# A change to a kernel

A Trainium2 kernel in Tile. Each change is traced through the code before it is run; then its result is given, and at the end why.

## The inputs

From the reference program:

~~~python
kernel_name = 'mk_perceiver_d2_seqx_r4_b8f390'
~~~

The reference program's inputs, by name, type and shape:

~~~text
x: float32 [16, 64, 256]
ctx_1024: float32 [16, 1601, 256]
mask_BxS_ik1: int32 [16, 64]
L0_xattn_Wq: float32 [256, 256]
L0_xattn_bq: float32 [256]
L0_xattn_Wk: float32 [256, 256]
L0_xattn_bk: float32 [256]
L0_xattn_Wv: float32 [256, 256]
L0_xattn_bv: float32 [256]
L0_xattn_Wfc: float32 [256, 256]
L0_xattn_bfc: float32 [256]
L0_attn_W_DQ: float32 [128, 16]
L0_attn_W_UQ: float32 [16, 128]
L0_attn_W_DKV: float32 [256, 16]
L0_attn_W_UKV: float32 [32, 256]
L0_attn_W_QR: float32 [64, 16]
L0_attn_W_KR: float32 [64, 16]
L0_attn_W_O: float32 [16, 16]
L0_attn_q_norm_w: float32 [16]
L0_attn_k_norm_w: float32 [16]
L0_ffn_tile_sigs: float32 [8, 32]
L0_ffn_W: float32 [8, 256, 256]
L0_ffn_b: float32 [8, 256]
L1_xattn_Wq: float32 [256, 256]
L1_xattn_bq: float32 [256]
L1_xattn_Wk: float32 [256, 256]
L1_xattn_bk: float32 [256]
L1_xattn_Wv: float32 [256, 256]
L1_xattn_bv: float32 [256]
L1_attn_W_in: float32 [2056, 256]
L1_attn_conv_w: float32 [512, 1, 4]
L1_attn_conv_b: float32 [512]
L1_attn_A_log: float32 [8, 64]
L1_attn_D: float32 [8]
L1_attn_dt_bias: float32 [8]
L1_attn_W_out: float32 [256, 512]
L1_ffn_gate_w: float32 [64, 256]
L1_ffn_gate_bias: float32 [64]
L1_ffn_We_gate: float32 [64, 256, 128]
L1_ffn_We_up: float32 [64, 256, 128]
L1_ffn_We_down: float32 [64, 128, 256]
L1_ffn_Ws_gate: float32 [256, 128]
L1_ffn_Ws_up: float32 [256, 128]
L1_ffn_Ws_down: float32 [128, 256]
~~~

## The kernel

This version passes the check below. Parts that the changes do not touch are left out, as marked.

~~~python
import math
from contextlib import ExitStack
import numpy as np
import concourse.bass as bass
import concourse.tile as tile
from concourse import mybir
from concourse._compat import with_exitstack
F32 = mybir.dt.float32
I32 = mybir.dt.int32
U32 = mybir.dt.uint32
AF = mybir.ActivationFunctionType
ALU = mybir.AluOpType
AX = mybir.AxisListType
PSUM = bass.MemoryType.PSUM
P = 128
B, S, D = 16, 64, 256
NTOK = B * S
NG = NTOK // P
SK = 1601
KC = 12
KMAIN = KC * P
KREM = SK - KMAIN
H, HD = 16, 16
NT_FFN = 8
NL = 6
NH, DS = 8, 64
DI = 512
E, F, TOPK = 64, 128, 8
CAP = 192
NBLK = 6
NQUAD = E // 4
QROWS = NBLK * P
NSLOT = NQUAD * QROWS
NOSLOT = 1 << 14
DX = D + 2 * TOPK
NAHEAD, NPE = 5, 4
BIG = 3.0e38
EPS_RMS = 1.1920929e-07
_COLS = {}
def _layout(parts):
    at = 0
    for name, width in parts:
        _COLS[name] = (at, width)
        at += width
    return at
NCONST = _layout(
# ... lines 47 to 70 left out
    def put(name, a):
        at, width = _COLS[name]
        c[: a.shape[0], at : at + width] = a.reshape(a.shape[0], width)
# ... lines 74 to 113 left out
def _bc(ap, axis, n):
    v = ap.unsqueeze(axis)
    shape = list(v.shape)
    shape[axis] = n
    return v.to_broadcast(shape)
@with_exitstack
def perceiver_kernel(ctx: ExitStack, tc: tile.TileContext, a: dict, consts: bass.AP, out: bass.AP):
    nc = tc.nc
    V, A, G, T = nc.vector, nc.scalar, nc.gpsimd, nc.tensor
    cst = ctx.enter_context(tc.tile_pool(name="cst", bufs=1))
    small = ctx.enter_context(tc.tile_pool(name="small", bufs=4))
    ct = cst.tile([P, NCONST1], F32, name="ct")
    nc.sync.dma_start(out=ct, in_=consts[:, 0:NCONST1])
    def const(name, rows=P):
        at, width = _COLS[name]
        return ct[:rows, at : at + width]
    def const2(name):
        at, width = _COLS[name]
        return ct2[:, at - NCONST2 : at - NCONST2 + width]
    ident = const("ident")
    dram = ctx.enter_context(tc.tile_pool(name="dram", bufs=1, space=bass.MemoryType.DRAM))
    xbuf = dram.tile([NSLOT, DX], F32, name="xbuf")
    ybuf = dram.tile([NTOK * TOPK, D], F32, name="ybuf")
    x = cst.tile([P, NG, D], F32, name="x")
    nc.scalar.dma_start(out=x, in_=a["x"].rearrange("b s d -> (b s) d").rearrange("(g p) d -> p g d", p=P))
    neghalf = cst.tile([P, 32], F32, name="neghalf")
    G.memset(neghalf, -0.5)
    ones = cst.tile([1, P], F32, name="ones")
    G.memset(ones, 1.0)
    zero = cst.tile([P, DX // 2], F32, name="zero")
# ... lines 144 to 146 left out
    def clear(lo, hi):
        nc.sync.dma_start(out=xbuf0[:, 2 * lo : 2 * hi, :], in_=_bc(zero, 1, 2 * (hi - lo)))
        lo, hi = (n * NTOK * TOPK // NSLOT for n in (lo, hi))
        nc.sync.dma_start(out=ybuf0[:, 2 * lo : 2 * hi, :], in_=_bc(zero[:, 0 : D // 2], 1, 2 * (hi - lo)))
    flip = [0]
    def evac(dst, src):
        flip[0] ^= 1
        if flip[0]:
            V.tensor_copy(dst, src)
        else:
            A.copy(dst, src)
    def layernorm(src, name, xn, parted=False):
        st = small.tile([P, 6], F32, tag="ln_st", name=f"st_{name}")
        V.bn_stats(st, src)
        mv = small.tile([P, 2], F32, tag="ln_mv", name=f"mv_{name}")
        V.bn_aggr(mv, st)
        ve = small.tile([P, 1], F32, tag="ln_ve", name=f"ve_{name}")
        V.tensor_scalar(ve, mv[:, 1:2], 1e-5, None, ALU.add)
        rs = small.tile([P, 1], F32, tag="ln_rs", name=f"rs_{name}")
        G.tensor_tensor(rs, ve, neghalf[:, 0:1], ALU.pow)
        if parted:
            src, to = src.rearrange("p (k c) -> p k c", c=2), xn.rearrange("p (c k) -> p k c", c=2)
        else:
            to = xn
        V.tensor_scalar(to, src, mv[:, 0:1], rs, ALU.subtract, ALU.mult)
        return xn
    ps_b = ctx.enter_context(tc.tile_pool(name="ps_b", bufs=8, space=PSUM))
    def psb(shape, name):
        return ps_b.tile(shape, F32, tag="b", name=name)
    pst = psm = psb
    def drive(*kinds):
        now, holder = 0.0, None
        state = [{"limit": limit, "todo": list(makers), "active": []} for limit, makers in kinds]
        while True:
            for k in state:
                while k["todo"] and sum(not c["tail"] for c in k["active"]) < k["limit"]:
                    k["active"].append({"gen": k["todo"].pop(0)(), "at": now, "want": False, "tail": False, "of": k["active"]})
            active = [c for k in state for c in k["active"]]
            if not active:
                return
            free = [c for c in active if not c["want"] or holder in (None, id(c))]
            c = next((c for c in free if c["at"] <= now), None) or min(free, key=lambda c: c["at"])
            now = max(now, c["at"])
            if c["want"]:
                holder, c["want"] = id(c), False
# ... lines 192 to 196 left out
            now += cost
            c["at"] = now + gap
            c["want"] = sign == "want"
            c["tail"] = c["tail"] or sign == "tail"
# ... lines 201 to 203 left out
    sw = {"done": 0, "routed": 0}
    segd = dram.tile([NG * NH, (NL + 1) * P], F32, name="segd")
    def until(test):
        while not test():
            yield 0, 0.5
    def inlet(g, tile1, tile2):
        yield from until(lambda: "winT" in sw)
        xnT, winT = sw["xnT"], sw["winT"]
        tk = slice(g * P, (g + 1) * P)
        xn = layernorm(x[:, g, :], f"ss{g}", tile1([P, D], f"xn_ss{g}"))
        yield 0, 2.8
        pt = pst([P, 2, P], f"psx_ss{g}")
        for c in range(2):
            T.transpose(pt[:, c, :], xn[:, c * P : (c + 1) * P], ident)
        evac(xnT[:, :, tk], pt)
        yield 0.3, 0.6
        pm = psm([P, 4, P], f"ps_xi_{g}")
        for j in range(4):
            for c in range(2):
                T.matmul(pm[:, j, :], lhsT=winT[:, c, j, :], rhs=xnT[:, c, tk], start=c == 0, stop=c == 1)
        xp = sw["xps"][g % 2]
        A.copy(xp[:, :, :, 3 : S + 3], pm.rearrange("p j (b t) -> p j b t", b=2))
        pm = psm([P, NH], f"ps_dt_{g}")
        for c in range(2):
            T.matmul(pm, lhsT=xnT[:, c, tk], rhs=sw["wdtT"][:, c, :], start=c == 0, stop=c == 1)
        V.tensor_tensor(sw["dtr"][:, g, :], pm, sw["dtb"], ALU.add)
        xc = tile2([P, 4, 2, S], f"xc_{g}")
        for j in range(4):
            A.activation(xc[:, j, :, :], xp[:, j, :, 0:S], AF.Identity, bias=sw["cbh"][:, j : j + 1], scale=sw["cwh"][:, j, 0:1])
        for j in range(4):
            for k in range(1, 4):
                V.scalar_tensor_tensor(xc[:, j, :, :], xp[:, j, :, k : k + S], sw["cwh"][:, j, k : k + 1], xc[:, j, :, :], ALU.mult, ALU.add)
        xcf = xc.rearrange("p j b t -> p (j b t)")
        th = tile2([P, 512], f"xth_{g}")
        A.activation(th, xcf, AF.Tanh)
        V.scalar_tensor_tensor(xcf, th, 1.0, xcf, ALU.add, ALU.mult)
        yield 2.2, 5.5
        pt = pst([P, 4, P], f"ps_xt_{g}")
        for j in range(4):
            T.transpose(pt[:, j, :], xcf[:, j * P : (j + 1) * P], ident)
        evac(sw["xtok"][:, g, :], pt.rearrange("p j k -> p (j k)"))
        sw["done"] += 1
        yield 0.55, 0
    def sums(lo, hi):
        yield from until(lambda: sw["done"] >= hi)
        dv = sw["dtr"][:, lo:hi, :].rearrange("p g n -> p (g n)")
        n = (hi - lo) * NH
        def sp(name):
            return sw["pool"].tile([P, n], F32, tag=f"sp_{name}", name=f"sp_{name}_{lo}")
# ... lines 253 to 273 left out
        sg = sw["pool"].tile([n, (NL + 1) * P], F32, tag="sg", name=f"sg_{lo}")
# ... lines 275 to 281 left out
    with ExitStack() as p1:
        w1 = p1.enter_context(tc.tile_pool(name="w1", bufs=1))
        wrk = p1.enter_context(tc.tile_pool(name="wk", bufs=2))
        even = ExitStack()
        cxa = even.enter_context(tc.tile_pool(name="cxa", bufs=2, side="right"))
        setup = p1.enter_context(ExitStack())
        stg = setup.enter_context(tc.tile_pool(name="stg", bufs=4))
        cxb = []
        def tile1(shape, name):
            return wrk.tile(shape, F32, tag="k", bufs=14, name=name)
        def tile2(shape, name):
            return wrk.tile(shape, F32, tag="d", bufs=9, name=name)
        cns, cTs = {}, {}
        def load_ctx(b):
            if b >= B:
                return
            if b in (0, 1, 5, 6, 9, 12, 13):
                cn = cxa.tile([P, KC + 1, D], F32, tag="cn", name=f"cn_{b}")
            else:
                cn = cxb[0].tile([P, KC + 1, D], F32, tag="cn", bufs=3, name=f"cn_{b}")
            nc.sync.dma_start(out=cn[:, 0:KC, :], in_=a["ctx_1024"][b, 0:KMAIN, :].rearrange("(p c) d -> p c d", c=KC))
            nc.sync.dma_start(out=cn[0:KREM, KC, :], in_=a["ctx_1024"][b, KMAIN:SK, :])
            cns[b] = cn
        def turn_ctx(b):
            cn = cns[b]
            cT = (cxb[0] if b // 2 % 2 else cxa).tile([P, 2, SK], F32, tag="cT", bufs=2, name=f"cT_{b}")
            cTs[b] = cT
            for q in range(KC // 4):
                for c in range(2):
                    ps = pst([P, 4, P], f"psc_{b}_{c}_{q}")
                    for j in range(4):
                        T.transpose(ps[:, j, :], cn[:, 4 * q + j, c * P : (c + 1) * P], ident)
                    evac(cT[:, c, q * 512 : (q + 1) * 512], ps.rearrange("p j k -> p (j k)"))
                    yield 0.55, 0
            ps = pst([P, 2, KREM], f"psr_{b}")
            for c in range(2):
                T.transpose(ps[:, c, :], cn[0:KREM, KC, c * P : (c + 1) * P], ident[0:KREM, 0:KREM])
            evac(cT[:, :, KMAIN:SK], ps)
            yield 0.2, 0
        rows = stg.tile([28, P], F32, tag="rows", bufs=1, name="rows")
        at = [0]
        where = {}
        def add_rows(name, src):
            n = src.shape[0]
            nc.scalar.dma_start(out=rows[at[0] : at[0] + n, :], in_=src)
            where[name] = at[0]
            at[0] += n
        for name in ("L0_xattn_bq", "L0_xattn_bk", "L0_xattn_bv", "L1_xattn_bq", "L1_xattn_bk", "L1_attn_conv_b"):
            add_rows(name, a[name].rearrange("(r p) -> r p", p=P))
        add_rows("L1_attn_A_log", a["L1_attn_A_log"].rearrange("(r n) s -> r (n s)", n=2))
        for name in ("L0_attn_q_norm_w", "L0_attn_k_norm_w"):
            src = a[name]
            nc.scalar.dma_start(
                out=rows[at[0] : at[0] + 1, :].rearrange("r (h d) -> r h d", d=HD),
                in_=_bc(src.unsqueeze(0), 1, 8),
            )
            where[name] = at[0]
            at[0] += 1
        nrow = at[0]
        ps = pst([P, 28], "ps_rows")
        T.transpose(ps[:, 0:nrow], rows[0:nrow, :], ident[0:nrow, 0:nrow])
        cols = cst.tile([P, 28], F32, name="cols")
        V.tensor_copy(cols[:, 0:nrow], ps[:, 0:nrow])
        def col(name, j=0, n=1):
            return cols[:, where[name] + j : where[name] + j + n]
        mi = stg.tile([NG, P], I32, tag="mi", bufs=1, name="mi")
        nc.scalar.dma_start(out=mi, in_=a["mask_BxS_ik1"].rearrange("b s -> (b s)").rearrange("(g p) -> g p", p=P))
        mf = stg.tile([NG, P], F32, tag="mf", bufs=1, name="mf")
# ... lines 350 to 352 left out
        scl0 = cst.tile([P, NG], F32, name="scl0")
        V.tensor_scalar(scl0, ps, 1.0 / 16.0, None, ALU.mult)
        scl1 = cst.tile([P, NG], F32, name="scl1")
        G.memset(scl1, 1.0 / 16.0)
        def load_w(name, pool=stg, tag="wl"):
            t = pool.tile([P, 2, D], F32, tag=tag, name=f"w_{name}")
            nc.sync.dma_start(out=t, in_=a[name].rearrange("(c p) d -> p c d", p=P))
            return t
        def transposed(w, name):
            o = stg.tile([P, 2, D], F32, tag="wT", bufs=2, name=f"wT_{name}")
            for c in range(2):
                pt = pst([P, 2, P], f"pswT_{name}_{c}")
                for r in range(2):
                    T.transpose(pt[:, r, :], w[:, r, c * P : (c + 1) * P], ident)
                evac(o[:, c, :], pt.rearrange("p r k -> p (r k)"))
            return o
        def product(lhs, rhs, name):
            o = w1.tile([P, 2, D], F32, tag=f"pr_{name}", name=f"pr_{name}")
            pm = psm([P, 2, D], f"pspr_{name}")
            for c in range(2):
                for k in range(2):
                    T.matmul(pm[:, c, :], lhsT=lhs[:, k, c * P : (c + 1) * P], rhs=rhs[:, k, :], start=k == 0, stop=k == 1)
            evac(o, pm)
            return o
        def vecs(lhs, rhs_cols, name):
            o = w1.tile([P, 2], F32, tag=f"vc_{name}", name=f"vc_{name}")
            pm = psm([P, 2], f"psvc_{name}")
            for c in range(2):
                for k in range(2):
                    T.matmul(pm[:, c : c + 1], lhsT=lhs[:, k, c * P : (c + 1) * P], rhs=rhs_cols[:, k : k + 1], start=k == 0, stop=k == 1)
            V.tensor_copy(o, pm)
            return o
        def dot_all(u, v, name):
            o = w1.tile([P, 1], F32, tag=f"dt_{name}", name=f"dt_{name}")
            ub = stg.tile([P, 2, P], F32, tag="ub", bufs=1, name=f"ub_{name}")
            V.tensor_copy(ub, _bc(u, 2, P))
            pm = psm([P, 1], f"psdt_{name}")
            for k in range(2):
                T.matmul(pm, lhsT=ub[:, k, :], rhs=v[:, k : k + 1], start=k == 0, stop=k == 1)
            V.tensor_copy(o, pm)
            return o
# ... lines 394 to 397 left out
        bfc = stg.tile([1, D], F32, tag="brow", bufs=1, name="bfc")
# ... lines 399 to 405 left out
        bvb = stg.tile([P, 2, P], F32, tag="ub", bufs=1, name="bvb")
# ... lines 407 to 410 left out
        T.matmul(pm, lhsT=ones, rhs=bfc, start=False, stop=True)
        m0 = w1.tile([P, D], F32, name="m0")
        V.tensor_copy(m0, pm)
        wts = {"a": (A0, bA0, u0, s0, M0, m0)}
        def load_L1():
            wq, wk = (load_w(f"L1_xattn_{n}") for n in ("Wq", "Wk"))
            M1 = load_w("L1_xattn_Wv", w1, "L1v")
            m1 = w1.tile([P, D], F32, name="m1")
# ... lines 419 to 429 left out
            yield 2.0, 0
            wts["b"] = (A1, bA1, u1, s1, M1, m1)
        def cross(g, lay):
            Aw, bA, u, s, M, m = wts[lay]
            scl = (scl0 if lay == "a" else scl1)[:, g : g + 1]
            nm = f"{lay}_{g}"
            xs = x[:, g, :]
            xn = layernorm(xs, f"xa{nm}", tile1([P, D], f"xn_{nm}"))
# ... lines 438 to 452 left out
            cc = small.tile([P, 1], F32, tag="cc", name=f"cc_{nm}")
            V.tensor_tensor(cc, pc, s, ALU.add)
            yield 1.3, 0.2, "want"
            mx4 = small.tile([P, 4], F32, tag="mx4", name=f"mx4_{nm}")
            scs, pas = [], []
            for j in range(4):
# ... lines 459 to 469 left out
                V.reduce_max(mx4[:, j : j + 1], sc, AX.X)
                scs.append(sc)
                if j < 3:
                    yield 1.75, 0
            mx = small.tile([P, 1], F32, tag="mx", name=f"mx_{nm}")
            V.reduce_max(mx, mx4, AX.X)
            tot = small.tile([P, 1], F32, tag="tot", name=f"tot_{nm}")
            V.tensor_tensor(tot, mx, cc, ALU.add)
            off = small.tile([P, 1], F32, tag="off", name=f"off_{nm}")
            V.tensor_scalar(off, cc, tot, scl, ALU.subtract, ALU.mult)
            sm4 = small.tile([P, 4], F32, tag="sm4", name=f"sm4_{nm}")
            for j in range(4):
                n = min(512, SK - 512 * j)
                pa = tile2([P, n], f"pa_{nm}_{j}")
                A.activation(pa, scs[j], AF.Exp, bias=off, scale=scl, accum_out=sm4[:, j : j + 1])
                pas.append(pa)
            yield 0.3, 2.0, "free"
            sm = small.tile([P, 1], F32, tag="sm", name=f"sm_{nm}")
            V.reduce_sum(sm, sm4, AX.X)
            ri = small.tile([P, 1], F32, tag="ri", name=f"ri_{nm}")
# ... lines 490 to 492 left out
            def turn(j):
                n = min(512, SK - 512 * j)
                k = (n + P - 1) // P
                pt = pst([min(n, P), k, P], f"pspa_{nm}_{j}")
                for i in range(k):
                    T.transpose(pt[:, i, :], pas[j][:, i * P : min(n, (i + 1) * P)], ident)
                paT = tile2([min(n, P), k, P], f"paT_{nm}_{j}")
                evac(paT, pt)
                paTs[j] = paT
            def weigh(j, i):
                k, r = 4 * j + i, P if j < 3 else KREM
                for b in range(2):
                    T.matmul(
                        po[b * 64 : (b + 1) * 64, :],
                        lhsT=paTs[j][:, i, b * 64 : (b + 1) * 64],
                        rhs=cns[2 * g + b][0:r, k, :],
                        start=k == 0,
                        stop=k == KC,
                    )
# ... lines 512 to 519 left out
                        yield 1.05, 0
                yield 1.05, 0
                if j < 2:
                    turn(j + 2)
                    yield 0.5, 0
            weigh(3, 0)
            yield 0.5, 0.6
            o = tile1([P, D], f"o_{nm}")
            A.activation(o, po, AF.Copy, scale=ri)
            pt = pst([P, 2, P], f"poT_{nm}")
            for c in range(2):
                T.transpose(pt[:, c, :], o[:, c * P : (c + 1) * P], ident)
            oT = tile1([P, 2, P], f"oT_{nm}")
# ... lines 533 to 539 left out
        def turned(xn, name):
            ps = psb([P, 2, P], f"psx_{name}")
            for c in range(2):
                T.transpose(ps[:, c, :], xn[:, c * P : (c + 1) * P], ident)
            dst = tile1([P, 2, P], f"xnT_{name}")
            evac(dst, ps)
            return dst
        def rep(src, k, n, name):
            o = stg.tile([k, 8, n], F32, tag="rep", bufs=4, name=f"rep_{name}")
            V.tensor_copy(o, _bc(src, 1, 8))
            return o.rearrange("k h n -> k (h n)")
        def load_mla():
            bd = const("bd")
            dq = stg.tile([P, HD], F32, tag="dq", bufs=1, name="dq")
            nc.scalar.dma_start(out=dq, in_=a["L0_attn_W_DQ"])
            uq = stg.tile([HD, P], F32, tag="uq", bufs=1, name="uq")
            nc.scalar.dma_start(out=uq, in_=a["L0_attn_W_UQ"])
            dkv = stg.tile([P, 2, HD], F32, tag="dkv", bufs=1, name="dkv")
            nc.scalar.dma_start(out=dkv, in_=a["L0_attn_W_DKV"].rearrange("(c p) d -> p c d", p=P))
            ukv = stg.tile([2 * HD, 2 * P], F32, tag="ukv", bufs=1, name="ukv")
            nc.scalar.dma_start(out=ukv, in_=a["L0_attn_W_UKV"])
            qr = stg.tile([64, HD], F32, tag="qr", bufs=1, name="qr")
            nc.scalar.dma_start(out=qr, in_=a["L0_attn_W_QR"])
            kr = stg.tile([64, HD], F32, tag="kr", bufs=1, name="kr")
            nc.scalar.dma_start(out=kr, in_=a["L0_attn_W_KR"])
            wo = stg.tile([HD, HD], F32, tag="wo", bufs=1, name="wo")
            nc.scalar.dma_start(out=wo, in_=a["L0_attn_W_O"])
            nw = stg.tile([P, 2, 8, HD], F32, tag="nw", bufs=1, name="nw")
# ... lines 568 to 570 left out
            yield 0, 0
            pt = pst([P, 128], "ps_mla")
            T.transpose(pt[:, 0:16], uq, ident[0:16, 0:16])
            for c in range(2):
                T.transpose(pt[:, 16 + 32 * c : 48 + 32 * c], ukv[:, c * P : (c + 1) * P], ident[0:32, 0:32])
            T.transpose(pt[0:HD, 80:96], wo, ident[0:16, 0:16])
            ut = stg.tile([P, 80], F32, tag="ut", bufs=1, name="ut")
            V.tensor_copy(ut, pt[:, 0:80])
            woT = stg.tile([HD, HD], F32, tag="woT", bufs=1, name="woT")
# ... lines 580 to 582 left out
            wqk = w1.tile([P, 3, P], F32, name="wqk")
            wvo = w1.tile([P, P], F32, name="wvo")
            wkr = w1.tile([P, P], F32, name="wkr")
# ... lines 586 to 602 left out
            avT = stg.tile([HD, HD], F32, tag="avT", bufs=1, name="avT")
# ... lines 604 to 608 left out
            vbs = [w1.tile([P, 2, 4, 34], F32, name=f"vb{i}") for i in range(4)]
            for vb in vbs:
                V.tensor_copy(vb[:, :, :, 32:34], _bc(_bc(const("nsel"), 1, 4), 1, 2))
            wts["m"] = (wqk, wvo, wkr, vbs)
            yield 0.3, 0
        def mla(g):
            wqk, wvo, wkr, vbs = wts["m"]
            xs = x[:, g, :]
            xn = layernorm(xs, f"ml{g}", tile1([P, D], f"xn_ml{g}"))
# ... lines 618 to 620 left out
            pqs = []
            sq = tile2([P, 2, 2 * P], f"msq_{g}")
            for c in range(2):
                pq = psm([P, 3 * P], f"mq_{g}_{c}")
# ... lines 625 to 627 left out
            ms = small.tile([P, 32], F32, tag="mms", name=f"mms_{g}")
            V.reduce_sum(ms, sq.rearrange("p c (n d) -> p (c n) d", d=HD), AX.X)
            me = small.tile([P, 32], F32, tag="mme", name=f"mme_{g}")
            V.tensor_scalar(me, ms, 1.0 / HD, EPS_RMS, ALU.mult, ALU.add)
            rr = small.tile([P, 32], F32, tag="mrr", name=f"mrr_{g}")
            V.tensor_scalar(rr.bitcast(I32), me.bitcast(I32), -0.5, 1597463007.0, ALU.mult, ALU.add)
            for i in range(4):
                t = small.tile([P, 32], F32, tag="mt", name=f"mt_{g}_{i}")
# ... lines 636 to 695 left out
            for i in range(2):
# ... lines 697 to 704 left out
                mx = small.tile([P, 8], F32, tag="mmx", name=f"mmx_{g}_{i}")
# ... lines 706 to 731 left out
            ri = small.tile([P, 8, 2], F32, tag="mri", name=f"mri_{g}")
# ... lines 733 to 742 left out
        def load_ffn():
            sg = stg.tile([NT_FFN, 32], F32, tag="sg", bufs=1, name="sg")
            nc.scalar.dma_start(out=sg, in_=a["L0_ffn_tile_sigs"])
            bs = stg.tile([NT_FFN, D], F32, tag="bs", bufs=1, name="bs")
            nc.scalar.dma_start(out=bs, in_=a["L0_ffn_b"])
            pos = stg.tile([NT_FFN, 32], F32, tag="sgp", bufs=1, name="sgp")
            V.tensor_scalar(pos, sg, 0.0, None, ALU.is_gt)
            sgn = stg.tile([NT_FFN, 32], F32, tag="sgn", bufs=1, name="sgn")
            V.scalar_tensor_tensor(sgn, sg, 0.0, pos, ALU.is_lt, ALU.subtract, reverse1=True)
            pt = pst([32, NT_FFN], "ps_sg")
            T.transpose(pt, sgn, ident[0:NT_FFN, 0:NT_FFN])
            sgT = stg.tile([32, NT_FFN], F32, tag="sgT", bufs=1, name="sgT")
# ... lines 755 to 758 left out
            mx = stg.tile([P, 1], F32, tag="rmx", bufs=1, name="rmx")
            V.reduce_max(mx, pm, AX.X)
            key = stg.tile([P, NT_FFN], F32, tag="rkey", bufs=1, name="rkey")
            V.scalar_tensor_tensor(key, pm, mx, const("rev"), ALU.is_ge, ALU.mult)
            km = stg.tile([P, 1], F32, tag="rkm", bufs=1, name="rkm")
            V.reduce_max(km, key, AX.X)
            oh = stg.tile([P, NT_FFN], F32, tag="roh", bufs=1, name="roh")
            V.tensor_scalar(oh, key, km, None, ALU.is_equal)
            yield 0.2, 1.2
            pt = pst([NT_FFN, P], "ps_oh")
            T.transpose(pt, oh, ident)
            ohT = stg.tile([NT_FFN, P], F32, tag="ohT", bufs=1, name="ohT")
# ... lines 771 to 774 left out
            fb = w1.tile([P, D], F32, name="fb")
            V.tensor_copy(fb, pm)
            sel = stg.tile([NT_FFN, NT_FFN, P], F32, tag="sel", bufs=1, name="sel")
            V.tensor_copy(sel, _bc(ident[0:NT_FFN, 0:NT_FFN], 2, P))
            ohb = w1.tile([P, NT_FFN, P], F32, name="ohb")
            for half in range(2):
                pm = psm([P, 4, P], f"ps_ohb{half}")
                for j in range(4):
                    T.matmul(pm[:, j, :], lhsT=sel[:, half * 4 + j, :], rhs=ohT, start=True, stop=True)
                evac(ohb[:, half * 4 : half * 4 + 4, :], pm)
            yield 1.5, 0
            fw = w1.tile([P, NT_FFN, 2, D], F32, name="fw")
            for t in range(NT_FFN):
                wl = stg.tile([P, 2, D], F32, tag="wl", name=f"fwl_{t}")
                nc.sync.dma_start(out=wl, in_=a["L0_ffn_W"][t].rearrange("(c p) d -> p c d", p=P))
                for c in range(2):
                    pt = pst([P, 2, P], f"ps_fw_{t}_{c}")
                    for r in range(2):
                        T.transpose(pt[:, r, :], wl[:, r, c * P : (c + 1) * P], ident)
                    evac(fw[:, t, c, :], pt.rearrange("p r k -> p (r k)"))
                yield 0.6, 0.3
            wts["f"] = (fw, ohb, fb)
        def ffn(g):
            fw, ohb, fb = wts["f"]
            xs = x[:, g, :]
            xn = layernorm(xs, f"ff{g}", tile1([P, D], f"xn_ff{g}"))
# ... lines 801 to 806 left out
            for h in range(4):
                xm = tile2([P, 2, 2, P], f"fxm_{g}_{h}")
                V.tensor_tensor(xm, _bc(xnT, 1, 2), _bc(ohb[:, 2 * h : 2 * h + 2, :], 2, 2), ALU.mult)
                for t in range(2):
                    for c in range(2):
# ... lines 812 to 817 left out
                        )
                yield 1.0 if h else 1.0, 0
            V.tensor_tensor(xs, py, xb, ALU.add)
            yield 0, 0.4
        def chain(g):
            yield from turn_ctx(2 * g)
            yield from turn_ctx(2 * g + 1)
            if g:
                load_ctx(2 * g + 2)
                load_ctx(2 * g + 3)
                clear(12 * g, 12 * g + 12)
            yield from cross(g, "a")
            while "ready" not in wts:
                yield 0, 0.5
            yield from mla(g)
            yield from ffn(g)
            yield from cross(g, "b")
            wts["chains"] = g + 1
        def prepare():
            yield from load_L1()
            yield from load_mla()
            yield from load_ffn()
            setup.close()
            cxb.append(p1.enter_context(tc.tile_pool(name="cxb", bufs=2)))
            load_ctx(2)
            load_ctx(3)
            clear(0, 12)
            wts["ready"] = True
        def prepare_ssm():
            yield from until(lambda: wts.get("chains") == NG - 1)
            even.close()
            keep = ctx.enter_context(tc.tile_pool(name="keep", bufs=1, side="right", reuse_waits="tile"))
            ssm_w = p2.enter_context(tc.tile_pool(name="ssm_w", bufs=1, side="right", reuse_waits="tile"))
            st2 = p1.enter_context(tc.tile_pool(name="st2", bufs=1, side="right", reuse_waits="tile"))
            W_in = a["L1_attn_W_in"]
            heads = W_in[2 * DI :, :].rearrange("(j q r) d -> j q r d", q=2, r=2 * DS + 1)
            sw["xtok"] = keep.tile([P, NG, DI], F32, name="xtok")
            sw["xnT"] = keep.tile([P, 2, NTOK], F32, name="xnTm")
            winT = ssm_w.tile([P, 2, 16, P], F32, name="winT")
            wdt = st2.tile([NH, D], F32, tag="wdt", bufs=1, name="wdt")
            nc.scalar.dma_start(out=wdt, in_=W_in[2 * DI :, :].rearrange("(n r) d -> n r d", r=2 * DS + 1)[:, 2 * DS, :])
            cw = ssm_w.tile([P, 4, 4], F32, name="cw")
            nc.scalar.dma_start(out=cw, in_=a["L1_attn_conv_w"].rearrange("(c p) o k -> p c (o k)", p=P))
            dtb = sw["dtb"] = ssm_w.tile([P, NH], F32, name="dtb")
            nc.scalar.dma_start(out=dtb, in_=a["L1_attn_dt_bias"].partition_broadcast(P))
            cwh = sw["cwh"] = ssm_w.tile([P, 4, 4], F32, name="cwh")
            V.tensor_scalar(cwh, cw, 0.5, None, ALU.mult)
            cbh = sw["cbh"] = ssm_w.tile([P, 4], F32, name="cbh")
            V.tensor_scalar(cbh, col("L1_attn_conv_b", 0, 4), 0.5, None, ALU.mult)
            sw["pool"] = ssm_w
            sw["kmat"] = ssm_w.tile([P, (NL + 1) * P], F32, name="kmat")
            nc.scalar.dma_start(out=sw["kmat"], in_=consts[:, NCONST1 : NCONST1 + (NL + 1) * P])
            sw["dtr"] = ssm_w.tile([P, NG, NH], F32, name="dtr")
            xps = sw["xps"] = [ssm_w.tile([P, 4, 2, S + 3], F32, name=f"xp{i}") for i in range(2)]
            for xp in xps:
                G.memset(xp[:, :, :, 0:3], 0.0)
            for q in range(4):
                w = st2.tile([P, 4, D], F32, tag="wl2", name=f"wl_{q}")
                if q < 2:
                    nc.sync.dma_start(out=w, in_=W_in[q * DI : (q + 1) * DI, :].rearrange("(r p) d -> p r d", p=P))
                else:
                    for i in range(2):
                        nc.sync.dma_start(
                            out=w[i * 64 : (i + 1) * 64, :, :],
                            in_=heads[:, i, (q - 2) * DS : (q - 1) * DS, :].rearrange("j s d -> s j d"),
                        )
                for c in range(2):
                    pt = pst([P, 4, P], f"ps_win_{q}_{c}")
                    for j in range(4):
                        T.transpose(pt[:, j, :], w[:, j, c * P : (c + 1) * P], ident)
                    dst = winT[:, c, 4 * q : 4 * q + 4, :]
                    if q == 1:
                        A.activation(dst, pt, AF.Copy, scale=0.5)
                    else:
                        evac(dst, pt)
                    yield 0.55, 0
            wdtT = sw["wdtT"] = ssm_w.tile([P, 2, NH], F32, name="wdtT")
            pt = pst([P, 2, NH], "ps_wdt")
            for c in range(2):
                T.transpose(pt[:, c, :], wdt[:, c * P : (c + 1) * P], ident[0:NH, 0:NH])
            V.tensor_copy(wdtT, pt)
            sw["winT"] = winT
            yield 0.2, 0
        def maker(gen, *args):
            return lambda: gen(*args)
        drive(
            (2, [maker(chain, 0), prepare] + [maker(chain, g) for g in range(1, NG)]),
            (1, [prepare_ssm]),
            (2, [maker(inlet, g, tile1, tile2) for g in range(4)]),
            (1, [maker(sums, 0, 4)]),
        )
    cst2 = ctx.enter_context(tc.tile_pool(name="cst2", bufs=1))
    ct2 = cst2.tile([P, NCONST - NCONST2], F32, name="ct2")
    ring = ctx.enter_context(tc.tile_pool(name="ring", bufs=1))
    rt = ctx.enter_context(tc.tile_pool(name="rt", bufs=1))
    rts = ctx.enter_context(tc.tile_pool(name="rts", bufs=2))
    loaded = []
    def load_shared():
        w = ring.tile([P, 3 * D], F32, name="wsh")
        for i, n in enumerate(("gate", "up", "down")):
            v = a[f"L1_ffn_Ws_{n}"]
            nc.sync.dma_start(out=w[:, i * D : (i + 1) * D], in_=v if i == 2 else v.rearrange("(p c) f -> p (c f)", c=2))
        loaded.append(w)
    xtok, xnTm = sw["xtok"], sw["xnT"]
    xr = xtok[:, :, 0:D]
    wt = rt.tile([P, NG, E], F32, name="wt")
    key = rt.tile([P, NG, E], F32, name="key")
    k8 = xtok[:, :, D : D + TOPK]
    idx = rt.tile([P, NG, TOPK], I32, name="idx")
    seen = rt.tile([P, E], F32, name="seen")
    most = rt.tile([P, 1], I32, name="most")
    gw = rt.tile([E, D], F32, name="gw")
    gb = rt.tile([P, E], F32, name="gb")
    gwT = rt.tile([P, 2, E], F32, name="gwT")
    scatters, arrivals = [], []
    def load_route():
        nc.scalar.dma_start(out=gw, in_=a["L1_ffn_gate_w"])
        nc.scalar.dma_start(out=gb, in_=a["L1_ffn_gate_bias"].partition_broadcast(P))
        gwp = rt.tile([E, 2, P], F32, name="gwp")
        V.tensor_copy(gwp.rearrange("e c k -> e k c"), gw.rearrange("e (k c) -> e k c", c=2))
        pt = pst([P, 2, E], "ps_gw")
        for c in range(2):
            T.transpose(pt[:, c, :], gwp[:, c, :], ident[0:E, 0:E])
        V.tensor_copy(gwT, pt)
    posts = []
    def post(n):
        for g, k in [posts.pop(0) for _ in range(min(n, len(posts)))]:
# ... lines 945 to 954 left out
            tc.add_to_no_dep_group("rows", sct.ins)
            scatters.append(sct)
    def route(g):
        def tmp(shape, name):
            return rts.tile(shape, F32, tag=name, name=f"{name}_{g}")
        tk = slice(g * P, (g + 1) * P)
        layernorm(x[:, g, :], f"mo{g}", xr[:, g, :], parted=True)
        yield 0, 2.8
        pt = pst([P, 2, P], f"psx_mo{g}")
        for c in range(2):
            T.transpose(pt[:, c, :], xr[:, g, c * P : (c + 1) * P], ident)
# ... lines 966 to 971 left out
        sig = tmp([P, E], "sig")
        A.activation(sig, pl, AF.Exp, scale=-1.0)
        V.tensor_scalar(sig, sig, 1.0, None, ALU.add)
        V.reciprocal(sig, sig)
# ... lines 976 to 1009 left out
        T.matmul(pp, lhsT=const2("before"), rhs=sel, start=True, stop=g == 0)
# ... lines 1011 to 1021 left out
        V.tensor_scalar(idx[:, g, :], k8[:, g, :], -1.0, float(NOSLOT), ALU.mult, ALU.add)
        if g == NG - 1:
            pn = psm([P, E], "ps_most")
            T.matmul(pn, lhsT=const2("ones"), rhs=seen, start=True, stop=False)
            T.matmul(pn, lhsT=const2("ones"), rhs=sel, start=False, stop=True)
            V.reduce_max(most, pn, AX.X)
        elif g == 0:
            V.tensor_copy(seen, sel)
        else:
            V.tensor_tensor(seen, seen, sel, ALU.add)
        posts.extend((g, k) for k in range(TOPK))
        if g >= NG - 2:
            post(len(posts))
        V.tensor_tensor(wt[:, g, :], sel, sig, ALU.mult)
# ... lines 1036 to 1041 left out
    with p2:
        w2 = p2.enter_context(tc.tile_pool(name="w2", bufs=1, reuse_waits="tile"))
        wrk = p2.enter_context(tc.tile_pool(name="wrk3", bufs=2, reuse_waits="tile"))
        winT = sw["winT"]
        nc.scalar.dma_start(out=ct2, in_=consts[:, NCONST2:NCONST])
        lvl = const2("lvl").rearrange("p (l k) -> p l k", l=NL).bitcast(U32)
        Db = w2.tile([P, NH], F32, name="Db")
        nc.scalar.dma_start(out=Db, in_=a["L1_attn_D"].partition_broadcast(P))
        wo = wrk.tile([P, 2, DI], F32, tag="pc", name="wo2")
        nc.scalar.dma_start(out=wo, in_=a["L1_attn_W_out"].rearrange("(r p) d -> p r d", p=P))
        load_shared()
        woT = w2.tile([P, 4, D], F32, name="woT2")
        Ac = w2.tile([P, 4], F32, name="Ac")
        A.activation(Ac, col("L1_attn_A_log", 0, 4), AF.Exp)
        V.tensor_scalar(Ac, Ac, BIG, -1.0, ALU.min, ALU.mult)
        pbs = [w2.tile([P, NL, 4, P], F32, name=f"pb{i}") for i in range(2)]
        gts = [w2.tile([P, NH, P], F32, name=f"gt{i}") for i in range(2)]
        for t in pbs + gts:
            G.memset(t, 0.0)
        def half(v, lev, side):
            h = 1 << lev
            return v.rearrange("p j (k u h) -> p j k u h", u=2, h=h)[:, :, :, side, :]
        def outward():
            load_route()
            for h in range(2):
                pt = pst([P, 2, 2, P], f"ps_wo_{h}")
                for j in range(2):
                    for r in range(2):
                        T.transpose(pt[:, j, r, :], wo[:, r, (2 * h + j) * P : (2 * h + j + 1) * P], ident)
                evac(woT[:, 2 * h : 2 * h + 2, :], pt.rearrange("p j r k -> p j (r k)"))
            yield 1.3, 0
        def scan(g):
            pb, gt = pbs[g % 2], gts[g % 2]
            tk = slice(g * P, (g + 1) * P)
            yield from until(lambda: sw["summed"] > g)
            e = wrk.tile([P, 4, NL + 1, P], F32, tag="e", name=f"e_{g}")
            src = segd.rearrange("(g j q) k -> g q j k", j=4, q=2)
            for q in range(2):
                nc.sync.dma_start(
                    out=e[q * 64 : (q + 1) * 64, :, :, :].rearrange("p j l k -> p j (l k)"),
                    in_=src[g, q].partition_broadcast(64),
                )
            dts = e[:, :, NL, :]
            for j in range(4):
                A.activation(e[:, j, 0:NL, :], e[:, j, 0:NL, :], AF.Exp, scale=Ac[:, j : j + 1])
            yield 0, 12.0
            pm = psm([P, 4, P], f"ps_B_{g}")
            for j in range(4):
                for c in range(2):
                    T.matmul(pm[:, j, :], lhsT=winT[:, c, 8 + j, :], rhs=xnTm[:, c, tk], start=c == 0, stop=c == 1)
            bt = wrk.tile([P, 4, P], F32, tag="bt", name=f"bt_{g}")
            V.tensor_tensor(bt, pm, dts, ALU.mult)
            yield 1.8, 0
            pm = psm([P, 4, P], f"ps_C_{g}")
            for j in range(4):
                for c in range(2):
                    T.matmul(pm[:, j, :], lhsT=winT[:, c, 12 + j, :], rhs=xnTm[:, c, tk], start=c == 0, stop=c == 1)
            cT = wrk.tile([P, 4, P], F32, tag="cT2", name=f"cT_{g}")
            A.copy(cT, pm)
            yield 1.8, 0
            pm = psm([P, DI], f"ps_z_{g}")
            for c in range(2):
                T.matmul(
                    pm,
                    lhsT=xnTm[:, c, tk],
                    rhs=winT[:, c, 4:8, :].rearrange("p j k -> p (j k)"),
                    start=c == 0,
                    stop=c == 1,
                )
            zt = wrk.tile([P, DI], F32, tag="zt", name=f"zt_{g}")
            A.activation(zt, pm, AF.Tanh)
            pc = wrk.tile([P, NL, 4, 64], F32, tag="pc", name=f"pc_{g}")
# ... lines 1114 to 1120 left out
            pd = wrk.tile([P, 4, P], F32, tag="pd", name=f"pd_{g}")
# ... lines 1122 to 1148 left out
            dg = wrk.tile([P, NH], F32, tag="dg", name=f"dg_{g}")
            V.tensor_tensor(dg, pm, Db, ALU.add)
            yt = wrk.tile([P, DI], F32, tag="yt", name=f"yt_{g}")
# ... lines 1152 to 1159 left out
            yield 1.8, 1.6
            pt = pst([P, 4, P], f"ps_yT_{g}")
            for j in range(4):
                T.transpose(pt[:, j, :], yt[:, j * P : (j + 1) * P], ident)
            yT = wrk.tile([P, 4, P], F32, tag="yT", name=f"yT_{g}")
            A.copy(yT, pt)
            yield 0.55, 0.7
            pm = psm([P, D], f"ps_o_{g}")
            for j in range(4):
                T.matmul(pm, lhsT=yT[:, j, :], rhs=woT[:, j, :], start=j == 0, stop=j == 3)
            V.tensor_tensor(x[:, g, :], x[:, g, :], pm, ALU.add)
            yield 2.0, 0.5, "tail"
            yield from route(g)
        def shared():
            w = loaded[0]
            wg, wu = (w[:, i * D : (i + 1) * D].rearrange("p (c f) -> p c f", c=2) for i in range(2))
            wd = w[:, 2 * D : 3 * D]
            for q in range(4):
                yield from until(lambda: sw["routed"] >= 2 * q + 2)
                tk = slice(q * 256, (q + 1) * 256)
                pe = psb([P, 2, 256], f"ps_se_{q}")
# ... lines 1181 to 1183 left out
                th = wide("xth")([P, 256], f"th_s{q}")
                A.activation(th, pe[:, 0, :], AF.Tanh, scale=0.5)
                hT = wide("xc")([P, 256], f"hT_s{q}")
                V.scalar_tensor_tensor(hT, th, 1.0, pe[:, 0, :], ALU.add, ALU.mult)
# ... lines 1188 to 1194 left out
        def wide(tag):
            return lambda shape, name: wrk.tile(shape, F32, tag=tag, name=name)
        def wtile2(shape, name):
            return wide("xth" if name.startswith("xth") else "xc")(shape, name)
        drive(
            (2, [maker(inlet, g, wide("xn"), wtile2) for g in range(4, NG)]),
            (1, [maker(sums, 4, NG)]),
            (2, [maker(scan, g) for g in range(NG)]),
            (1, [outward, shared]),
        )
    hid = ctx.enter_context(tc.tile_pool(name="hid", bufs=3, reuse_waits="tile"))
    def after(i, others):
        for o in others:
            tc.add_manual_dep(i.ins, o.ins.name, mybir.DependencyInfo(mybir.DependencyClass.Sync, mybir.DependencyReason.DATA), reason="rows")
    wqs, xgs, goals, xTs, hTs, yos, pys = [], [], [], [], {}, {}, {}
    def wide_slot(name):
        return hid.tile([P, 4, 3 * D], F32, tag="wq", bufs=NAHEAD, name=name)
    def load_quad(q):
        w = wide_slot(f"wq_{q}")
        for i, n in enumerate(("gate", "up", "down")):
            v = a[f"L1_ffn_We_{n}"][4 * q : 4 * q + 4]
            v = v.rearrange("e p d -> p e d") if i == 2 else v.rearrange("e (p c) f -> p e (c f)", c=2)
            nc.sync.dma_start(out=w[:, :, i * D : (i + 1) * D], in_=v)
        wqs.append(w)
    def fetch(q):
        xg = hid.tile([P, NBLK, DX], F32, tag="xg", bufs=3, name=f"xg_{q}")
        after(nc.sync.dma_start(out=xg, in_=xbuf[q * QROWS : (q + 1) * QROWS, :].rearrange("(p s) d -> p s d", p=P)), scatters)
        mine = hid.tile([P, NBLK, TOPK], F32, tag="mine", bufs=2, name=f"mine_{q}")
        V.scalar_tensor_tensor(mine, xg[:, :, D : D + TOPK], float(q * QROWS), _bc(const2("own"), 2, TOPK), ALU.add, ALU.is_equal)
        V.tensor_tensor(mine, mine, xg[:, :, D + TOPK : DX], ALU.mult)
        left = hid.tile([P, NBLK], F32, tag="left", bufs=2, name=f"left_{q}")
        V.reduce_sum(left, mine, AX.X)
        goal = hid.tile([P, NBLK], I32, tag="goal", bufs=4, name=f"goal_{q}")
        V.tensor_scalar(goal, left, -1.0, float(NOSLOT), ALU.mult, ALU.add)
        xgs.append(xg)
        goals.append(goal)
        xTs.append(hid.tile([P, 4, 2, CAP], F32, tag="xT", bufs=2, name=f"xT_{q}"))
    def turn(q, part):
        pt = psb([P, 2, 2, P], f"ps_xT_{q}_{part}")
        xT = xTs[q]
        for s in range(2):
            for c in range(2):
                to = pt[:, c, s, :] if part == 2 else pt[:, s, c, :]
                T.transpose(to, xgs[q][:, 2 * part + s, c * P : (c + 1) * P], ident)
        if part == 2:
            A.copy(xT[:, :, :, P:CAP].rearrange("p i c k -> p c i k"), pt.rearrange("p c s (u k) -> p c (s u) k", u=2))
        else:
            V.tensor_copy(xT[:, 2 * part : 2 * part + 2, :, 0:P], pt)
    def up(e):
        q, i = divmod(e, 4)
        pe = psb([P, 2, CAP], f"ps_ee_{e}")
        for j in range(2):
            for c in range(2):
                w = wqs[q][:, i, j * D + c * F : j * D + (c + 1) * F]
                T.matmul(pe[:, j, :], lhsT=w, rhs=xTs[q][:, i, c, :], start=c == 0, stop=c == 1)
        hg = hid.tile([P, CAP], F32, tag="hg", name=f"hg_{e}")
        A.activation(hg, pe[:, 0, :], AF.Silu)
        hT = hid.tile([P, CAP], F32, tag="hT", bufs=5, name=f"hT_{e}")
        V.tensor_tensor(hT, hg, pe[:, 1, :], ALU.mult)
        hTs[e] = hT
# ... lines 1255 to 1267 left out
    def down(e):
        q, i = divmod(e, 4)
        if i % 2 == 0:
            pys[e // 2] = psb([P, 2, D], f"ps_ey_{e}")
            yos[e // 2] = hid.tile([P, 3, D], F32, tag="yo", bufs=4, name=f"yo_{e}")
        py, yo = pys[e // 2], yos[e // 2]
# ... lines 1274 to 1285 left out
    def weights(g):
        eq = hid.tile([P, TOPK, E], F32, tag="eq", bufs=1, name=f"eq_{g}")
        V.tensor_tensor(eq, _bc(key[:, g, :], 1, TOPK), _bc(k8[:, g, :], 2, E), ALU.is_equal)
        V.tensor_tensor(eq, eq, _bc(wt[:, g, :], 1, TOPK), ALU.mult)
        w8 = hid.tile([P, TOPK], F32, tag="w8", bufs=NG, name=f"w8_{g}")
        V.reduce_sum(w8, eq, AX.X)
        w8s.append(w8)
        dg = hid.tile([P, NPE, P], F32, tag="dgl", bufs=NG, name=f"dgl_{g}")
        V.tensor_tensor(dg, _bc(ident, 1, NPE), _bc(w8[:, 0:NPE], 2, P), ALU.mult)
        dgs.append(dg)
# ... lines 1296 to 1318 left out
    def collect(g):
        yg = wide_slot(f"yg_{g}").rearrange("p e d -> p (e d)")[:, 0 : TOPK * D]
        after(nc.sync.dma_start(out=yg, in_=rows[g]), arrivals)
        ygs.append(yg.rearrange("p (k d) -> p k d", k=TOPK))
    for g in range(NAHEAD):
        collect(g)
    for g in range(NG):
        py = psb([P, D], f"ps_sum_{g}")
        for k in range(NPE):
            T.matmul(py, lhsT=dgs[g][:, k, :], rhs=ygs[g][:, k, :], start=k == 0, stop=k == NPE - 1)
        acc = hid.tile([P, D], F32, tag="acc", bufs=3, name=f"acc_{g}")
# ... lines 1330 to 1336 left out
    with tc.If(n > CAP):
        with tc.For_i(0, E) as e:
            wg2 = hid.tile([P, 2 * F], F32, tag="dg", bufs=1, name="dg")
            wu2 = hid.tile([P, 2 * F], F32, tag="du", bufs=1, name="du")
            wg, wu = (t.rearrange("p (c f) -> p c f", c=2) for t in (wg2, wu2))
            wd = hid.tile([P, D], F32, tag="dd", bufs=1, name="dd")
# ... lines 1343 to 1345 left out
            we = hid.tile([P, NG], F32, tag="dw", bufs=1, name="dw")
            V.tensor_copy(we, wt[:, :, bass.ds(e, 1)].rearrange("p g e -> p (g e)"))
            for q in range(4):
# ... lines 1349 to 1353 left out
                hg = hid.tile([P, 256], F32, tag="hg", name=f"hg_d{q}")
                A.activation(hg, pe[:, 0, :], AF.Silu)
                hT = hid.tile([P, 256], F32, tag="hT", bufs=5, name=f"hT_d{q}")
# ... lines 1357 to 1365 left out
_INS = [
# ... lines 1367 to 1376 left out
def kernel(**inputs):
# ... lines 1378 to 1381 left out
    for name in _INS:
        v = np.ascontiguousarray(inputs[name])
        arrays[f"in_{name}_dram"] = v
        args[name] = nc.dram_tensor(f"in_{name}_dram", v.shape, mybir.dt.from_np(v.dtype), kind="ExternalInput").ap()
    arrays["consts_dram"] = _constants()
    consts = nc.dram_tensor("consts_dram", (P, NCONST), F32, kind="ExternalInput").ap()
    out = nc.dram_tensor("out_0_dram", (B, S, D), F32, kind="ExternalOutput").ap()
# ... lines 1389 to 1393 left out
~~~

## The check

Each version is built for the chip and then run in the instruction-level simulator with its race detector on. The run must end, and the outputs must be finite and agree with the reference within bounds. A version can fail by a data race, a semaphore race, a deadlock, NaN or inf, wrong values, a read of memory that it has not written, or a refusal by the build. The simulator fills memory that was never written with NaN and refuses most reads of bytes that still belong to an earlier tile. Tile gives a tile its slot at its first write; tiles of one tag take their slots in the order in which the code first writes them, while other ready work may be reordered; a deadlock over slots is found when the kernel is built.

## Change 1, to the kernel above

~~~diff
--- before.py
+++ after.py
@@ -230,14 +230,17 @@
         xc = tile2([P, 4, 2, S], f"xc_{g}")
         for j in range(4):
             A.activation(xc[:, j, :, :], xp[:, j, :, 0:S], AF.Identity, bias=sw["cbh"][:, j : j + 1], scale=sw["cwh"][:, j, 0:1])
+        yield 2.2, 0.6
         for j in range(4):
             for k in range(1, 4):
                 V.scalar_tensor_tensor(xc[:, j, :, :], xp[:, j, :, k : k + S], sw["cwh"][:, j, k : k + 1], xc[:, j, :, :], ALU.mult, ALU.add)
+            if j < 3:
+                yield 0, 0.8
         xcf = xc.rearrange("p j b t -> p (j b t)")
         th = tile2([P, 512], f"xth_{g}")
         A.activation(th, xcf, AF.Tanh)
         V.scalar_tensor_tensor(xcf, th, 1.0, xcf, ALU.add, ALU.mult)
-        yield 2.2, 5.5
+        yield 0, 2.2
         pt = pst([P, 4, P], f"ps_xt_{g}")
         for j in range(4):
             T.transpose(pt[:, j, :], xcf[:, j * P : (j + 1) * P], ident)
@@ -523,6 +526,7 @@
                     turn(j + 2)
                     yield 0.5, 0
             weigh(3, 0)
+            wts["weighed"] = g, lay
             yield 0.5, 0.6
             o = tile1([P, D], f"o_{nm}")
             A.activation(o, po, AF.Copy, scale=ri)
@@ -844,13 +848,30 @@
             clear(0, 12)
             wts["ready"] = True
         def prepare_ssm():
+            W_in = a["L1_attn_W_in"]
+            heads = W_in[2 * DI :, :].rearrange("(j q r) d -> j q r d", q=2, r=2 * DS + 1)
+            wls = []
+            def load_in(i):
+                q, r = divmod(i, 2)
+                w = tile2([P, 2, D], f"wl_{i}")
+                wls.append(w)
+                if q < 2:
+                    at = q * DI + r * 256
+                    nc.sync.dma_start(out=w, in_=W_in[at : at + 256, :].rearrange("(r p) d -> p r d", p=P))
+                else:
+                    for h in range(2):
+                        nc.sync.dma_start(
+                            out=w[h * 64 : (h + 1) * 64, :, :],
+                            in_=heads[2 * r : 2 * r + 2, h, (q - 2) * DS : (q - 1) * DS, :].rearrange("j s d -> s j d"),
+                        )
+            yield from until(lambda: wts.get("weighed") == (NG - 2, "b"))
+            for i in range(4):
+                load_in(i)
             yield from until(lambda: wts.get("chains") == NG - 1)
             even.close()
             keep = ctx.enter_context(tc.tile_pool(name="keep", bufs=1, side="right", reuse_waits="tile"))
             ssm_w = p2.enter_context(tc.tile_pool(name="ssm_w", bufs=1, side="right", reuse_waits="tile"))
             st2 = p1.enter_context(tc.tile_pool(name="st2", bufs=1, side="right", reuse_waits="tile"))
-            W_in = a["L1_attn_W_in"]
-            heads = W_in[2 * DI :, :].rearrange("(j q r) d -> j q r d", q=2, r=2 * DS + 1)
             sw["xtok"] = keep.tile([P, NG, DI], F32, name="xtok")
             sw["xnT"] = keep.tile([P, 2, NTOK], F32, name="xnTm")
             winT = ssm_w.tile([P, 2, 16, P], F32, name="winT")
@@ -871,26 +892,19 @@
             xps = sw["xps"] = [ssm_w.tile([P, 4, 2, S + 3], F32, name=f"xp{i}") for i in range(2)]
             for xp in xps:
                 G.memset(xp[:, :, :, 0:3], 0.0)
-            for q in range(4):
-                w = st2.tile([P, 4, D], F32, tag="wl2", name=f"wl_{q}")
-                if q < 2:
-                    nc.sync.dma_start(out=w, in_=W_in[q * DI : (q + 1) * DI, :].rearrange("(r p) d -> p r d", p=P))
+            for i in range(8):
+                pt = pst([P, 2, 2, P], f"ps_win_{i}")
+                for c in range(2):
+                    for j in range(2):
+                        T.transpose(pt[:, c, j, :], wls[i][:, j, c * P : (c + 1) * P], ident)
+                dst = winT[:, :, 2 * i : 2 * i + 2, :]
+                if i // 2 == 1:
+                    A.activation(dst, pt, AF.Copy, scale=0.5)
                 else:
-                    for i in range(2):
-                        nc.sync.dma_start(
-                            out=w[i * 64 : (i + 1) * 64, :, :],
-                            in_=heads[:, i, (q - 2) * DS : (q - 1) * DS, :].rearrange("j s d -> s j d"),
-                        )
-                for c in range(2):
-                    pt = pst([P, 4, P], f"ps_win_{q}_{c}")
-                    for j in range(4):
-                        T.transpose(pt[:, j, :], w[:, j, c * P : (c + 1) * P], ident)
-                    dst = winT[:, c, 4 * q : 4 * q + 4, :]
-                    if q == 1:
-                        A.activation(dst, pt, AF.Copy, scale=0.5)
-                    else:
-                        evac(dst, pt)
-                    yield 0.55, 0
+                    evac(dst, pt)
+                if i < 4:
+                    load_in(i + 4)
+                yield 0.55, 0.3
             wdtT = sw["wdtT"] = ssm_w.tile([P, 2, NH], F32, name="wdtT")
             pt = pst([P, 2, NH], "ps_wdt")
             for c in range(2):
@@ -933,6 +947,7 @@
     def load_route():
         nc.scalar.dma_start(out=gw, in_=a["L1_ffn_gate_w"])
         nc.scalar.dma_start(out=gb, in_=a["L1_ffn_gate_bias"].partition_broadcast(P))
+    def turn_route():
         gwp = rt.tile([E, 2, P], F32, name="gwp")
         V.tensor_copy(gwp.rearrange("e c k -> e k c"), gw.rearrange("e (k c) -> e k c", c=2))
         pt = pst([P, 2, E], "ps_gw")
@@ -1063,12 +1078,15 @@
             return v.rearrange("p j (k u h) -> p j k u h", u=2, h=h)[:, :, :, side, :]
         def outward():
             load_route()
+            yield 0, 14.0
+            turn_route()
             for h in range(2):
                 pt = pst([P, 2, 2, P], f"ps_wo_{h}")
                 for j in range(2):
                     for r in range(2):
                         T.transpose(pt[:, j, r, :], wo[:, r, (2 * h + j) * P : (2 * h + j + 1) * P], ident)
                 evac(woT[:, 2 * h : 2 * h + 2, :], pt.rearrange("p j r k -> p j (r k)"))
+            sw["outward"] = True
             yield 1.3, 0
         def scan(g):
             pb, gt = pbs[g % 2], gts[g % 2]
@@ -1164,6 +1182,7 @@
             yT = wrk.tile([P, 4, P], F32, tag="yT", name=f"yT_{g}")
             A.copy(yT, pt)
             yield 0.55, 0.7
+            yield from until(lambda: "outward" in sw)
             pm = psm([P, D], f"ps_o_{g}")
             for j in range(4):
                 T.matmul(pm, lhsT=yT[:, j, :], rhs=woT[:, j, :], start=j == 0, stop=j == 3)
~~~

### Trace

1. Hunks in order.
 - inlet: one yield after the Identity activations, one after each of j = 0..2 of the convolution, and smaller costs. It touches `xc`, `xp`, tag "d" in p1 and tags "xc"/"xth" in p2.
 - cross: `wts["weighed"] = g, lay` after `weigh(3, 0)`.
 - prepare_ssm: `W_in` and `heads` move up. `load_in` takes eight `[P, 2, D]` tiles from `tile2` (tag "d", 9 slots), four of them early. The `wl2` staging goes.
 - winT: eight PSUM tiles `[P, 2, 2, P]` in tag "b", and new slices of `winT`.
 - load_route splits off turn_route (`gwp`, `gwT`).
 - outward: a gap of 14.0 before turn_route, then a flag `sw["outward"]`.
 - scan: an `until` on that flag before the `woT` matmul.

2. Is the repacking of `W_in` the same data? Before, local j of group q went to `winT` block 4q+j. Now i = 2q+r fills blocks 2i and 2i+1 = 4q+2r+j.
 - i=0: rows 0..255 to blocks 0,1. i=3: q=1, r=1, at = 512+256 = 768, blocks 6,7; the old j=2 began at row 512+256 as well.
 - i=7: q=3, r=1, `heads[2:4, h, 64:128, :]` rearranged to [64, 2, 256], into `w[h*64:(h+1)*64]` of that shape, blocks 14,15.
 - The half scale applies where `i // 2 == 1`, so i=2,3, blocks 4..7, the former q=1.
 All eight agree with the old layout.

3. Is the new PSUM tile legal? [P,2,2,128] fp32 is 512 words, 2048 bytes, one bank. The four 128x128 transposes go to disjoint columns, nothing accumulates, and by the Trainium skill on PSUM, transposes packed into one bank may each clear the bits. `pt` and `winT[:, :, 2*i:2*i+2, :]` are both [P,2,2,P]. VectorE and ScalarE may read PSUM, and the writes go to SBUF.

4. Space: `[P, 2, D]` is 2048 bytes per partition, the same as `th` `[P, 512]`, so tag "d" does not grow. `st2` loses a 4 KiB tile and keeps `wdt`. `rt`'s `gwp` existed before. No sum is needed.

5. Names: in `load_in`, `at` is assigned locally, so the outer list `at` is not disturbed. `tile2` is the p1 closure over `wrk`; `wrk` is rebound only after the first drive, and every `load_in` runs inside it. `wls[i]` for i=4..7 is appended by `load_in(i + 4)` at trips 0..3, so trip 4 finds index 4.

6. Do four early "d" tiles starve a chain? They are asked for after chain 6 has emitted its last weigh in lay "b", so every `pa` and `paT` read of that chain is already emitted. Only chain 7 remains.
 - In cross it holds pa0..pa3 (4), and paT0 is first written only after `turn(0)` has read pa0: 4+4 = 8 of the 9 slots.
 - `turn(0)` was the last reader of pa0, which frees one for paT0. paT1 comes after pa1 is read, paT2 after pa2, paT3 after pa3.
 The peak fits with one slot to spare, through `T.transpose(pt[:, i, :], pas[j]...)`. In ffn the four `xm` are consumed in turn.

7. And mla with five slots? `msq` is printed; other "d" tiles of mla may stand in lines 618-742, which are left out, so the count cannot be formed. If mla kept six alive at once, `ps_win_0`, emitted later in tag "b", could not free a wl tile in time. No printed line shows that; this stays a risk.

8. Trips 0..3 of winT: `load_in(i + 4)` comes after the transposes of `wls[i]` in the code, so, counted in code order, no more than four wl tiles are still to be read. Trip 4 onwards only releases. The reads need `winT`, which lies where cxa was; chain 7 has 14//2%2 = 1 and uses `cxb` for `cT`, and its `cn` tiles 14 and 15 are in `cxb` too. So winT's space waits for chain 6 and not for chain 7. That wait runs one way.

9. Can the equality with (6, "b") be missed? The next writer is chain 7 at its own `weigh(3, 0)`. The drive takes the first generator with `at <= now`, chains first, so the poll runs when no chain is ready. After the flag, chain 6 yields `0.5, 0.6`. If chain 7 has not passed its own `yield 0.3, 2.0, "free"`, that gap (with layernorm and the wait for the holder) gives the poll time. A miss needs chain 7 inside its lay "a" weighing at that same moment, with no gap between. Chain 7 starts only when chain 5 has ended, while chain 6 is already well along, which makes that alignment unlikely; lines of drive and of the costs are left out. A miss would spin the build for ever. A small risk remains.

10. inlet yields: `xp = sw["xps"][g % 2]` is now read across several yields. Inlets 0 and 1 use different buffers. Inlet 2 would have to write xps[0] before inlet 0 emits its j=3 reads. Inlet 2 starts only when one of the first two ends, then yields 2.8 and 0.6 before its copy; inlet 0 starts first and has the same costs as inlet 1, so it is done by then. No PSUM tile is held over the new yields: `A.copy(xp...)` and the `dtr` add precede them.

11. "d" with inlets: `winT` enters `sw` after all eight wl are read. Two xc, one short-lived th and chain 7's four in cross make 7 of 9. In p2, "xc" has two slots for two inlets and `th` has its own tag. A `shared` tile queued behind them waits for inlets that need nothing from it.

12. Route split: `gwT` and `woT` used to be written before any scan's use by position. Now outward pauses 14.0 after loading. `sw["outward"] = True` follows both `evac(woT...)`, and scan yields until it before `rhs=woT[:, j, :]`; `route(g)` comes after that matmul. So both writers precede the readers in code. Polls have a gap of 0.5, so outward gets its turn.

13. The wait closes the values, but what of `wo2`, in tag "pc" with two slots? It now lives until outward resumes. pc_0 takes the other slot; pc_1 then needs either wo2 or pc_0 released. Scans 0 and 1 become ready after their gap of 12.0. With the printed first-ready choice, scan 0 comes before scan 1 and yields `1.8, 0`, so it starts on its pc_0 reads before scan 1 asks for pc_1; if turns rotate, outward resumes near 14 and frees wo2. A cycle would need scan 1's PSUM tiles ahead of scan 0's pc_0 readers; lines 1122-1148 are left out, and the printed yields do not show it.

14. Weighing: the new data layout, shapes and ordering flags all close. The riskiest new access is the set of early wl tiles in tag "d", closed for cross by pa0's release in `turn(0)`. What is left are slot or polling hangs (steps 7, 9, 13) that rest on unseen lines. The forecast is a pass, with deadlock as the likeliest alternative.

Verdict before the run: it passes the check (chance of passing: 69 in 100).

### Result

The version passed the check.

## Why change 1 passed

A near version read memory that it had not written, or went out of bounds:

~~~text
RuntimeError: Attempt to read data for sbuf tensor woT2_5269 (id: 938) accessed memory that's potentially conflicting with
  - ohb_555 (line 783, id: 110)
~~~

From that version to this one:

~~~diff
--- before.py
+++ after.py
@@ -1087,4 +1087,5 @@
                         T.transpose(pt[:, j, r, :], wo[:, r, (2 * h + j) * P : (2 * h + j + 1) * P], ident)
                 evac(woT[:, 2 * h : 2 * h + 2, :], pt.rearrange("p j r k -> p j (r k)"))
+            sw["outward"] = True
             yield 1.3, 0
         def scan(g):
@@ -1182,4 +1183,5 @@
             A.copy(yT, pt)
             yield 0.55, 0.7
+            yield from until(lambda: "outward" in sw)
             pm = psm([P, D], f"ps_o_{g}")
             for j in range(4):
~~~

The weakest place is `woT`. The change makes `outward` pause with `yield 0, 14.0` between `load_route()` and the writes of `woT`, so `drive` can emit a scan's `T.matmul(pm, lhsT=yT[:, j, :], rhs=woT[:, j, :], ...)` ahead of them. Tile orders accesses as the code emits them, so a read emitted before its write has no writer to wait for.

Two lines keep the order: `sw["outward"] = True`, set after both `evac(woT...)`, and `yield from until(lambda: "outward" in sw)` before the matmul. As `route(g)` follows that matmul, `gwT` is covered too, because `turn_route()` also runs before the flag.

The near version lacks just these two lines. Its message says that a read of `woT2` met bytes still belonging to `ohb`, a tile of the closed first phase. That is the matmul reading `woT` before its first write; the likely reason is that `drive`, part of which is left out, serves scans listed ahead of `outward` first, whatever the 14.0 says. In the kernel before the change no 14.0 pause stood there, so `outward` emitted `woT` in its first turn. The deciding rule, that bytes of an earlier tile may not be read, comes from the stated check and the message.

On a chip. No chip run of this version is shown, and a pass in the simulator leaves that open.

The trace in hindsight. The forecast was right. Step 12 decided it: it found the flag after both writes and the poll before the read, which is exactly what the near version lacks.

Recounted: 2048 bytes for the PSUM tile and for a `[P, 2, D]` tile, at = 768 for i=3, 4+4 = 8 slots in cross, 2+1+4 = 7 with the inlets. All hold.

The pass settles the open doubts as hangs in this build: tag "d" during mla (step 7), a missed `weighed` value (step 9) and `wo2` in tag "pc" (step 13). Those three rested on left-out lines. Step 10's claim that inlet 0 "is done by then" rested on guessed timing; the passing values are consistent with it.

To carry over. When a change puts a pause between a generator's start and its writes of a tile that another generator reads, look for a flag set after the last write and polled before the first read; a pause length alone does not fix the emission order.
